# A change to a kernel

A Trainium2 kernel in raw Bass. Each change is traced through the code before it is run; then its result is given, and at the end why.

## The inputs

From the reference program:

~~~python
kernel_name = 'mk_seq_postln_d1_jaxref_r8_e00cc0'
~~~

The reference program's inputs, by name, type and shape:

~~~text
L0_attn_hidden_states: float32 [16, 256, 128]
L0_attn_in_w_cls: float32 [384, 128]
L0_attn_in_b_cls: float32 [384]
L0_attn_out_w_cls: float32 [128, 128]
L0_attn_out_b_cls: float32 [128]
L0_attn_in_w_loc: float32 [384, 128]
L0_attn_in_b_loc: float32 [384]
L0_attn_out_w_loc: float32 [128, 128]
L0_attn_out_b_loc: float32 [128]
L0_ffn_gate_w: float32 [64, 128]
L0_ffn_gate_bias: float32 [64]
L0_ffn_We_gate: float32 [64, 128, 64]
L0_ffn_We_up: float32 [64, 128, 64]
L0_ffn_We_down: float32 [64, 64, 128]
L0_ffn_Ws_gate: float32 [128, 64]
L0_ffn_Ws_up: float32 [128, 64]
L0_ffn_Ws_down: float32 [64, 128]
~~~

## The kernel

This version passes the check below. Parts that the changes do not touch are left out, as marked.

~~~python
import numpy as np
import concourse.bass as bass
from concourse import mybir
from contextlib import ExitStack
P = 128
BATCH, SEQ, E = 16, 256, 128
HEADS, DH, WIN = 16, 8, 16
NG, GH = 4, 4
TOK = BATCH * SEQ
NT = SEQ // P
QT = P - 2 * WIN
QN = [QT, QT, SEQ - 2 * QT]
NW = len(QN)
XW = QT * (NW - 1) + P
EXP, F, TOPK, NGRP, TOPG = 64, 64, 8, 8, 4
GS = EXP // NGRP
NPAIR = EXP // 2 + 1
QUARTERS = 4
QTOK = TOK // QUARTERS
SUB = 512
NSUB = QTOK // SUB
NEG = -1e30
EPS = 1e-5
ROUTE_SCALE = 2.5
SM_SCALE = 1.0 / float(np.sqrt(DH))
C_ID = 0
C_MQ = C_ID + P
C_MT = C_MQ + NW * P
C_SELM = C_MT + NW * QT
C_HEAD = C_SELM + NG * P
C_J = C_HEAD + HEADS
C_TOK = C_J + EXP + 2
C_C = C_TOK + NT * P
C_N = C_C + 3
B_QK, B_V, B_O, B_N = 0, 8 * P, 9 * P, 10 * P
W_QK = 0
W_V = W_QK + 8 * P
W_O, W_OC, W_QC, W_KC, W_VC = (W_V + P * n for n in range(1, 6))
W_G = W_VC + P
W_BQC, W_BKC, W_BVC = W_G + EXP, W_G + EXP + 1, W_G + EXP + 2
W_N = W_BVC + 1
def build(nc, x, wsmall, brows, gbias, wexp, consts, out):
    f32, f32r, bf16 = mybir.dt.float32, mybir.dt.float32r, mybir.dt.bfloat16
    ALU, ACT, AX = mybir.AluOpType, mybir.ActivationFunctionType, mybir.AxisListType
    ctx = ExitStack()
    with ctx:
        def sb(name, shape, dt=f32):
            return ctx.enter_context(nc.sbuf_tensor(name, shape, dt))
        def sem(name):
            return ctx.enter_context(nc.semaphore(name))
        def hold(eng):
            eng.sem_inc(holds, 1)
# ... lines 53 to 77 left out
        QB = sb("QB", [P, 2, NG, SEQ], f32r)
        KP = sb("KP", [P, 2, NG, XW], f32r)
        V = sb("V", [P, 2, NW, HEADS, 32])
# ... lines 81 to 126 left out
        wl = sb("wl", [P, 3, 3, P], f32r)
        wsel = sb("wsel", [P, 3, 2, F], f32r)
        SG, SU, H = (V[:].rearrange("p i w h c -> p (i w h c)")[:, NSUB * SUB * n:NSUB * SUB * (n + 1)]
                     .rearrange("p (s n) -> p s n", s=NSUB) for n in range(3))
        hh = sb("hh", [P, 3, NSUB, SUB], f32r)
        hl = sb("hl", [P, 3, NSUB, SUB], f32r)
        YT = sb("YT", [P, NSUB, SUB])
# ... lines 134 to 136 left out
        ymv = sb("ymv", [P, 4, 2])
        yve = sb("yve", [P, 4])
        yrs = sb("yrs", [P, 4])
        yo = sb("yo", [P, NSUB, 4, E])
        bank = [ctx.enter_context(nc.psum_tensor(f"bank{n}", [P, 512], f32)) for n in range(8)]
        bkF, bkB = bank[0], bank[1]
        S_bk, ST_bk = bank[2:4], bank[4:6]
        bkT, bkC = bank[6], bank[7]
        bkTb = bkT[:].bitcast(bf16)
        G_bk, U_bk, W_bk, Y_bk = bank[0:2], bank[2:4], bank[4:6], bank[6:8]
        ld_c, ld_x, ld_r, cst_ok, pool_c = sem("ld_c"), sem("ld_x"), sem("ld_r"), sem("cst_ok"), sem("pool_c")
        xfree = sem("xfree")
        xT_ps, xT_sb = sem("xT_ps"), sem("xT_sb")
        qk_ps, qk_hi, qk_sb = sem("qk_ps"), sem("qk_hi"), sem("qk_sb")
        v_ps, v_sb = sem("v_ps"), sem("v_sb")
        cu_s, cr_s = sem("cu_s"), sem("cr_s")
        s_ps, smax, m_ps, m_sb = sem("s_ps"), sem("smax"), sem("m_ps"), sem("m_sb")
        st_ps, expd, pv_ps, cn, cT_ps = sem("st_ps"), sem("expd"), sem("pv_ps"), sem("cn"), sem("cT_ps")
        b_ps = sem("b_ps")
# ... lines 156 to 158 left out
        o_ps, dveq, var_s, pw_s, x1_s = sem("o_ps"), sem("dveq"), sem("var_s"), sem("pw_s"), sem("x1_s")
        x1T_ps, x1T_sb, g_ps, th_s, wc_s, w_ps, wT_s = (sem(n) for n in (
            "x1T_ps", "x1T_sb", "g_ps", "th_s", "wc_s", "w_ps", "wT_s"))
        x1c_s, x1l_s = sem("x1c_s"), sem("x1l_s")
        holds = sem("holds")
        yq = sem("yq")
        ld_w, wh_s, wl_s, wsel_s = sem("ld_w"), sem("wh_s"), sem("wl_s"), sem("wsel_s")
        g_ps2, u_ps, w_b, sg_s, su_s, h_s, hh_s, hl_s, y_ps = (sem(n) for n in (
            "g_ps2", "u_ps", "w_b", "sg_s", "su_s", "h_s", "hh_s", "hl_s", "y_ps"))
        yT_s, yt_ps, yrr, yvar, ypw, yo_s, st_o = (sem(n) for n in (
            "yT_s", "yt_ps", "yrr", "yvar", "ypw", "yo_s", "st_o"))
        block = ctx.enter_context(nc.Block())
        NQ = 4
        NS = NW * GH
        TRIOS = NPAIR // 3
        ATQ, BKQ = 10, 17
        @block.sync
        def _(sp):
            sp.dma_start(cst[:], consts).then_inc(ld_c, 16)
            sp.dma_start(wts[:], wsmall).then_inc(ld_c, 16)
            sp.dma_start(brow[:], brows).then_inc(ld_c, 16)
            sp.dma_start(gb[:], gbias.partition_broadcast(P)).then_inc(ld_c, 16)
            xv = x.rearrange("(b t p) e -> b p t e", t=NT, p=P)
            def load_x(b, u):
                sp.dma_start(xin[:, u], xv[b]).then_inc(ld_x, 16)
            def load_residual(b):
                sp.wait_ge(xfree, b + 1)
                hold(sp)
                sp.dma_start(xres[:], xv[b]).then_inc(ld_r, 16)
            load_x(0, 0)
            sp.wait_ge(ld_x, 16)
            load_x(1, 1)
            load_residual(0)
            with sp.Fori(0, BATCH // 2 - 1) as i:
                for u in range(2):
                    sp.wait_ge(clsV, 14 * i + 7 * u + 6)
                    hold(sp)
                    load_x(2 * i + 2 + u, u)
                    load_residual(2 * i + 1 + u)
            load_residual(BATCH - 1)
            def load(j, n, pair):
                sp.wait_ge(wl_s, n)
                hold(sp)
                sp.wait_ge(ld_w, 16 * n)
                hold(sp)
                sp.dma_start(wraw[:, (j + 1) % 3], wexp[pair]).then_inc(ld_w, 16)
            ov = out.rearrange("(q t p) e -> q p t e", t=SUB // P, p=P)
            sp.dma_start(wraw[:, 0], wexp[0]).then_inc(ld_w, 16)
            def store(q, s):
                i = NSUB * q + s - NSUB
                sp.wait_ge(yo_s, i + 1)
                hold(sp)
                sp.wait_ge(st_o, 16 * i + 32)
                hold(sp)
                sp.dma_start(ov[i], yo[:, s]).then_inc(st_o, 16)
            def load_trio(q, k, stores):
                for j in range(3):
                    load(j, q * NPAIR + 3 * k + j + 1, 3 * k + j + 1)
                    if stores and j < NSUB:
                        store(q, j)
            with sp.Fori(0, TRIOS) as k:
                load_trio(0, k, False)
            with sp.Fori(1, QUARTERS) as q:
                load_trio(q, 0, False)
                load_trio(q, 1, True)
                with sp.Fori(2, TRIOS) as k:
                    load_trio(q, k, False)
            for s in range(NSUB):
                store(QUARTERS, s)
            sp.wait_ge(st_o, 16 * QUARTERS * NSUB + 32)
        @block.gpsimd
        def _(pool):
# ... lines 231 to 234 left out
            pool.memset(negmb[:], 0.0).then_inc(pool_c, 1)
            pool.memset(gtop[:], 3e38).then_inc(pool_c, 1)
            pool.memset(ctxT[:], 0.0).then_inc(pool_c, 1)
            pool.memset(cpad[:], 0.0).then_inc(pool_c, 1)
            pool.memset(neg_half[:], -0.5).then_inc(pool_c, 1)
            pool.sem_inc(x1c_s, 1)
            pool.wait_ge(pool_c, 9)
            pool.memset(V[:, :, :, :, DH:DH + 1], 1.0).then_inc(pool_c, 1)
            pool.wait_ge(pool_c, 10)
            with pool.Fori(0, BATCH) as b:
                pool.wait_ge(var_s, b + 1)
                pool.tensor_tensor(rstd[:], veps[:], neg_half[:, 0:NT], ALU.pow).then_inc(pw_s, 1)
                pool.wait_ge(x1_s, b + 1)
                pool.tensor_copy(x1_all[:, bass.ds(NT * b, NT), :], x1t[:]).then_inc(x1c_s, 1)
                pool.wait_ge(x1T_sb, 2 * b + 2)
                pool.tensor_tensor(x1Tl[:, bass.ds(SEQ * b, SEQ)], x1Tf[:],
                                   x1Th[:, bass.ds(SEQ * b, SEQ)].bitcast(f32),
                                   ALU.subtract).then_inc(x1l_s, 1)
                pool.wait_ge(wr_s, b + 1)
                pool.tensor_tensor(wn[:], wun[:], wrec[:].unsqueeze(2).broadcast_to((P, NT, EXP)),
                                   ALU.mult).then_inc(poolq, 1)
                pool.wait_ge(poolq, 3 * b + 1)
                hold(pool)
                pool.tensor_scalar(wn[:], wn[:], ROUTE_SCALE, None, ALU.mult).then_inc(poolq, 1)
                pool.wait_ge(poolq, 3 * b + 2)
                hold(pool)
                pool.tensor_copy(wcat[:, :, 0], wn[:]).then_inc(poolq, 1)
                pool.wait_ge(poolq, 3 * b + 3)
                pool.tensor_tensor(wcat[:, :, 1], wn[:], wcat[:, :, 0].bitcast(f32), ALU.subtract).then_inc(wc_s, 1)
            def low_part(j, n):
                pool.wait_ge(wh_s, n + 1)
                pool.tensor_tensor(wl[:, j], wraw[:, j], wh[:, j].bitcast(f32), ALU.subtract).then_inc(wl_s, 1)
            def low_hidden(j, s, n):
                pool.wait_ge(hh_s, NSUB * n + s + 1)
                pool.tensor_tensor(hl[:, j, s], H[:, s], hh[:, j, s].bitcast(f32),
                                   ALU.subtract).then_inc(hl_s, 1)
            pool.sem_inc(wl_s, 2)
            pool.sem_inc(hl_s, 2)
            low_part(0, 0)
            def trio(q, k, tail, start=False):
                for j in range(3):
                    n = q * NPAIR + 3 * k + j
                    if not (start and j == 0):
                        low_hidden((j + 2) % 3, 1, n - 1)
                    low_part((j + 1) % 3, n + 1)
                    low_hidden(j, 0, n)
                    if tail and j > 0:
                        inverse_out(q, j - 1)
            def inverse_out(q, s):
                pool.wait_ge(yvar, NSUB * q + s - NSUB + 1)
                pool.tensor_tensor(yrs[:], yve[:], neg_half[:], ALU.pow).then_inc(ypw, 1)
            trio(0, 0, False, True)
            with pool.Fori(1, TRIOS) as k:
                trio(0, k, False)
            with pool.Fori(1, QUARTERS) as q:
                trio(q, 0, True)
                with pool.Fori(1, TRIOS) as k:
                    trio(q, k, False)
            low_hidden(2, 1, QUARTERS * NPAIR - 1)
            for s in range(NSUB):
                inverse_out(QUARTERS, s)
        @block.scalar
        def _(act):
# ... lines 298 to 303 left out
            act.activation(brow_h[:], brow[:], ACT.Copy).then_inc(cst_ok, 1)
            act.preload_act_table(ACT.Exp)
            act.sem_inc(expd, 2)
            act.sem_inc(cu_s, 1)
            act.sem_inc(cr_s, 1)
            act.sem_inc(th_s, 1)
            act.sem_inc(wT_s, 1)
            act.sem_inc(v_sb, 1)
            def x_rows(b, u):
                act.wait_ge(xT_ps, b + 1)
                act.activation(xT[:, u, WIN:WIN + SEQ], bkF[:, 0:SEQ], ACT.Copy).then_inc(xT_sb, 1)
            def high(b, k):
                act.wait_ge(qk_ps, NQ * b + k + 1)
                act.activation(hi4[:], bkF[:], ACT.Copy).then_inc(qk_hi, 1)
            def values(b, u):
                act.wait_ge(v_ps, b + 1)
                act.activation(V[:, u, :, :, 0:DH],
                               bkF[:, 0:NW * P].rearrange("p (w h d) -> p w h d", w=NW, h=HEADS),
                               ACT.Copy).then_inc(v_sb, 1)
            def max_row(b, t):
                act.wait_ge(m_ps, NW * b + t + 1)
                act.activation(negmT[:, 0:QN[t]], bkTb[:, 0:QN[t]], ACT.Copy).then_inc(m_sb, 1)
            def exps(b, t, groups=range(GH)):
                for r in groups:
                    act.wait_ge(st_ps, NS * b + GH * t + r + 1)
                    act.activation(Pe[:, r, :, 0:QN[t]],
                                   ST_bk[r % 2][:, 0:NG * QN[t]].rearrange("p (g q) -> p g q", g=NG),
                                   ACT.Exp, scale=SM_SCALE).then_inc(expd, 1)
            def context(b, t):
                act.wait_ge(pv_ps, NW * b + t + 1)
                act.activation(cu[:, 0:NG * QN[t]], bkC[:, 0:NG * QN[t]], ACT.Copy).then_inc(cu_s, 1)
            def ctx_rows(b, t):
                act.wait_ge(cT_ps, NW * b + t + 1)
                lo = 1 if t == 0 else 0
                act.activation(ctxT[:, QT * t + lo:QT * t + QN[t]], bkT[:, lo:QN[t]],
                               ACT.Copy).then_inc(cr_s, 1)
            def x1_rows(b):
                act.wait_ge(x1T_ps, b + 1)
                act.activation(x1Tf[:], bkB[:, 0:SEQ], ACT.Copy).then_inc(x1T_sb, 1)
                act.activation(x1Th[:, bass.ds(SEQ * b, SEQ)], bkB[:, 0:SEQ], ACT.Copy).then_inc(x1T_sb, 1)
            def gate_tanh(b):
                act.wait_ge(g_ps, b + 1)
                act.activation(th[:].rearrange("p j e -> p (j e)"), bkB[:, 0:NT * EXP], ACT.Tanh,
                               scale=0.5).then_inc(th_s, 1)
            def route_rows(b):
                act.wait_ge(w_ps, b + 1)
                act.activation(wT_all[:, bass.ds(SEQ * b, SEQ)], bkB[:, 0:SEQ], ACT.Copy).then_inc(wT_s, 1)
            def batch(b, u, back, front):
                max_row(b, 0)
                if front:
                    x_rows(b + 1, 1 - u)
                exps(b, 0, range(0, 2))
                if front:
                    high(b + 1, 0)
                exps(b, 0, range(2, GH))
                max_row(b, 1)
                if back:
                    x1_rows(b - 1)
                    gate_tanh(b - 1)
                act.wait_ge(clsP, 6 * b + 1)
                act.activation(cq[:], bkB[:, 0:1], ACT.Identity, bias=wts[:, W_BQC:W_BQC + 1]).then_inc(clsA, 1)
                context(b, 0)
                exps(b, 1)
                act.wait_ge(clsV, 7 * b + 3)
                act.activation(ca[:], bkB[0:HEADS, 0:SEQ], ACT.Exp, bias=cmax[:, 1:2], scale=SM_SCALE,
                               accum_out=csum[:, 0:1]).then_inc(clsA, 1)
                if front:
                    high(b + 1, 1)
                context(b, 1)
                ctx_rows(b, 0)
                max_row(b, 2)
                if front:
                    high(b + 1, 2)
                exps(b, 2, range(0, 2))
                if front:
                    high(b + 1, 3)
                exps(b, 2, range(2, GH))
                ctx_rows(b, 1)
                if front:
                    values(b + 1, 1 - u)
                context(b, 2)
                ctx_rows(b, 2)
                if back:
                    route_rows(b - 1)
            x_rows(0, 0)
            for k in range(NQ):
                high(0, k)
            values(0, 0)
            batch(0, 0, False, True)
            with act.Fori(0, BATCH // 2 - 1) as i:
                batch(2 * i + 1, 1, True, True)
                batch(2 * i + 2, 0, True, True)
            batch(BATCH - 1, 1, True, False)
            x1_rows(BATCH - 1)
            gate_tanh(BATCH - 1)
            route_rows(BATCH - 1)
            act.preload_act_table(ACT.Silu)
            act.sem_inc(sg_s, 2)
            act.sem_inc(yT_s, 2)
            def high_part(j, n):
                act.wait_ge(ld_w, 16 * n + 16)
                act.wait_ge(y_ps, NSUB * n + 1)
                act.activation(wh[:, j], wraw[:, j], ACT.Copy).then_inc(wh_s, 1)
            def hidden(s, n):
                act.wait_ge(g_ps2, NSUB * n + s + 1)
                act.wait_ge(su_s, NSUB * n + s + 1)
                act.activation(SG[:, s], G_bk[s][:], ACT.Silu).then_inc(sg_s, 1)
            def high_hidden(j, s, n):
                act.wait_ge(h_s, NSUB * n + s + 3)
                act.activation(hh[:, j, s], H[:, s], ACT.Copy).then_inc(hh_s, 1)
            high_part(0, 0)
            def out_rows(q, s):
                act.wait_ge(y_ps, NSUB * q * NPAIR + s + 4)
                act.activation(YT[:, s], Y_bk[s][:], ACT.Copy).then_inc(yT_s, 1)
            def trio(q, k, tail, start=False):
                for j in range(3):
                    n = q * NPAIR + 3 * k + j
                    hidden(0, n)
                    if tail and j == 0:
                        out_rows(q, 0)
                    if not (start and j == 0):
                        high_hidden((j + 2) % 3, 1, n - 1)
                    high_part((j + 1) % 3, n + 1)
                    hidden(1, n)
                    if tail and j == 0:
                        out_rows(q, 1)
                    high_hidden(j, 0, n)
            trio(0, 0, False, True)
            with act.Fori(1, TRIOS) as k:
                trio(0, k, False)
            with act.Fori(1, QUARTERS) as q:
                trio(q, 0, True)
                with act.Fori(1, TRIOS) as k:
                    trio(q, k, False)
            high_hidden(2, 1, QUARTERS * NPAIR - 1)
            for s in range(NSUB):
                out_rows(QUARTERS, s)
        @block.vector
        def _(dve):
            links = {}
            def link(ins, base, chain):
                links[chain] += 1
                ins.then_inc(chain, 1)
                dve.wait_ge(chain, base + links[chain])
            dve.wait_ge(cst_ok, 6)
            dve.scalar_tensor_tensor(brow_r[:], brow_h[:].bitcast(f32), c_b[0:4], brow[:],
                                     ALU.mult, ALU.add).then_inc(cst_ok, 1)
            dve.wait_ge(pool_c, 10)
            dve.sem_inc(smax, 2)
            dve.sem_inc(cn, 1)
            dve.sem_inc(xfree, 1)
            def rows_of(b, k, u):
                dve.wait_ge(qk_hi, NQ * b + k + 1)
                g = 2 * (k % 2)
                dst, c = (QB[:, u, g:g + 2, :], c_q) if k < 2 else (KP[:, u, g:g + 2, WIN:WIN + SEQ], c_k)
                dve.scalar_tensor_tensor(dst, hi4[:].bitcast(f32).rearrange("p (a s) -> p a s", a=2), c,
                                         bkF[:].rearrange("p (a s) -> p a s", a=2),
                                         ALU.mult, ALU.add).then_inc(qk_sb, 1)
            def maxima(b, t, groups=range(GH)):
                n = QN[t]
# ... lines 464 to 473 left out
            def normalise(b, t):
                n = QN[t]
                cv = bkT[0:n, :].rearrange("p (g r c) -> p g r c", g=NG, r=GH)
                dve.wait_ge(b_ps, NW * b + t + 1)
                link(dve.reciprocal(rec[0:n], cv[:, :, :, DH]), ATQ * b, dveq)
                dve.tensor_tensor(ctxn[0:n], cv[:, :, :, 0:DH],
                                  rec[0:n].unsqueeze(3).broadcast_to((n, NG, GH, DH)), ALU.mult).then_inc(cn, 1)
            def residual(b):
                base = BKQ * b
                dve.wait_ge(o_ps, b + 1)
                dve.wait_ge(ld_r, 16 * b + 16)
                dve.tensor_tensor(rr[:].rearrange("p j e -> p (j e)"), bkB[:, 0:NT * E],
                                  xres[:].rearrange("p j e -> p (j e)"), ALU.add).then_inc(xfree, 1)
                dve.wait_ge(xfree, b + 2)
                for j in range(NT):
                    last = dve.bn_stats(st6[:, j], rr[:, j])
                link(last, base, backq)
                hold(dve)
                for j in range(NT):
                    last = dve.bn_aggr(mv[:, j], st6[:, j])
                link(last, base, backq)
                dve.tensor_scalar(veps[:], mv[:, :, 1], EPS, None, ALU.add).then_inc(var_s, 1)
            def norm1(b):
                dve.wait_ge(pw_s, b + 1)
                dve.wait_ge(x1c_s, b + 1)
                for j in range(NT):
                    last = dve.tensor_scalar(x1t[:, j], rr[:, j], mv[:, j, 0:1], rstd[:, j:j + 1],
                                             ALU.subtract, ALU.mult)
                last.then_inc(x1_s, 1)
            def group_sums(b):
                base = BKQ * b
                dve.wait_ge(th_s, b + 2)
# ... lines 506 to 512 left out
                link(dve.tensor_tensor(gs[:], g8[:, :, :, 0], g8[:, :, :, 1], ALU.add), base, backq)
            def keep_groups(b):
                base = BKQ * b
                hold(dve)
# ... lines 517 to 525 left out
                link(dve.scalar_tensor_tensor(msk[:].rearrange("p j (a s) -> p j a s", a=NGRP),
                                              gout[:].unsqueeze(3).broadcast_to((P, NT, NGRP, GS)), NEG,
                                              sc[:].rearrange("p j (a s) -> p j a s", a=NGRP),
                                              ALU.mult, ALU.add), base, backq)
            def top_experts(b):
                base = BKQ * b
                hold(dve)
# ... lines 533 to 540 left out
                link(dve.tensor_tensor(wun[:], sg[:], sel[:], ALU.mult), base, backq)
            def inverse_sums(b):
                base = BKQ * b
                link(dve.reduce_sum(wsum[:], wun[:], AX.X), base, backq)
                link(dve.tensor_scalar(wsum[:], wsum[:], 1e-20, None, ALU.add), base, backq)
                dve.reciprocal(wrec[:], wsum[:]).then_inc(wr_s, 1)
            def cls_max(b):
                dve.wait_ge(clsP, 6 * b + 3)
                link(dve.tensor_reduce(cmax[:, 0:1], bkB[0:HEADS, 0:SEQ], AX.X, ALU.max, negate=True), ATQ * b, dveq)
                dve.tensor_scalar(cmax[:, 1:2], cmax[:, 0:1], SM_SCALE, None, ALU.mult).then_inc(clsV, 1)
            def cls_probs(b):
                dve.wait_ge(clsA, 2 * b + 2)
                link(dve.reciprocal(csum[:, 1:2], csum[:, 0:1]), ATQ * b, dveq)
                dve.tensor_scalar(ca[:], ca[:], csum[:, 1:2], None, ALU.mult).then_inc(clsV, 1)
            def cls_ctx(b):
                dve.wait_ge(clsP, 6 * b + 6)
                link(dve.tensor_tensor(cmm[:], bkB[:, 0:HEADS], head_mask, ALU.mult), ATQ * b, dveq)
                link(dve.reduce_sum(cctx[:], cmm[:], AX.X), ATQ * b, dveq)
                dve.tensor_tensor(cpad[:, 0:1], cctx[:], wts[:, W_BVC:W_BVC + 1], ALU.add).then_inc(clsV, 1)
            def cls_copy(b, k, dst, cols):
                dve.wait_ge(clsP, 6 * b + k)
                dve.tensor_copy(dst, bkB[:, 0:cols]).then_inc(clsV, 1)
            def batch(b, u, back, front):
                links[dveq] = links[backq] = 0
                maxima(b, 0, range(2, GH))
                maxima(b, 1)
                if back:
                    residual(b - 1)
                    norm1(b - 1)
                if front:
                    rows_of(b + 1, 0, 1 - u)
                maxima(b, 2)
                dve.wait_ge(clsA, 2 * b + 1)
                dve.tensor_scalar(qblk[:], head_mask, cq[:, 0:1], None, ALU.mult).then_inc(clsV, 1)
                if back:
                    group_sums(b - 1)
                cls_copy(b, 2, cqt[:], HEADS)
                normalise(b, 0)
                cls_max(b)
                cls_probs(b)
                if front:
                    rows_of(b + 1, 1, 1 - u)
                if back:
                    keep_groups(b - 1)
                cls_copy(b, 4, cat[:].rearrange("p j h -> p (j h)"), NT * HEADS)
                if front:
                    rows_of(b + 1, 2, 1 - u)
                cls_copy(b, 5, cxb[:], HEADS)
                normalise(b, 1)
                if back:
                    top_experts(b - 1)
                if front:
                    rows_of(b + 1, 3, 1 - u)
                if back:
                    inverse_sums(b - 1)
                cls_ctx(b)
                if front:
                    maxima(b + 1, 0, range(0, 2))
                normalise(b, 2)
                assert links[dveq] == ATQ and links[backq] in (0, BKQ), links
            for k in range(NQ):
                rows_of(0, k, 0)
            maxima(0, 0, range(0, 2))
            batch(0, 0, False, True)
            with dve.Fori(0, BATCH // 2 - 1) as i:
                batch(2 * i + 1, 1, True, True)
                batch(2 * i + 2, 0, True, True)
            batch(BATCH - 1, 1, True, False)
            links[backq] = 0
            for part in (residual, norm1, group_sums, keep_groups, top_experts, inverse_sums):
                part(BATCH - 1)
            dve.wait_ge(x1c_s, BATCH + 1)
            dve.sem_inc(su_s, 2)
            dve.sem_inc(h_s, 2)
            dve.sem_inc(yrr, 2)
            dve.sem_inc(st_o, 32)
            def hidden(s, n, routed):
                c = NSUB * n + s
                dve.wait_ge(sg_s, c + 3)
                dve.wait_ge(u_ps, c + 1)
                dve.tensor_tensor(SU[:, s], SG[:, s], U_bk[s][:], ALU.mult).then_inc(su_s, 1)
                dve.wait_ge(su_s, c + 3)
                dve.wait_ge(hl_s, c + 1)
                if routed is None:
                    dve.tensor_copy(H[:, s], SU[:, s]).then_inc(h_s, 1)
                else:
                    dve.wait_ge(w_b, routed + s + 1)
                    dve.tensor_tensor(H[:, s], SU[:, s], W_bk[s][:], ALU.mult).then_inc(h_s, 1)
            YL = 2
            def select(j, pair):
                dve.tensor_copy(wsel[:, (j + 1) % 3], jsel[:, bass.ds(2 * pair, 2)].unsqueeze(2)
                                .broadcast_to((P, 2, F))).then_inc(wsel_s, 1)
            def add_x1(q, s):
                i = NSUB * q + s - NSUB
                dve.wait_ge(yt_ps, i + 1)
                dve.tensor_tensor(yr[:, s], W_bk[s][:].rearrange("p (t e) -> p t e", e=E),
                                  x1_all[:, bass.ds((SUB // P) * i, SUB // P), :], ALU.add).then_inc(yrr, 1)
            def statistics(q, s):
# ... lines 639 to 649 left out
            def finish(q, s):
                i = NSUB * q + s - NSUB
                dve.wait_ge(ypw, i + 1)
                dve.wait_ge(st_o, 16 * i + 16)
                for t in range(SUB // P):
                    last = dve.tensor_scalar(yo[:, s, t], yr[:, s, t], ymv[:, t, 0:1], yrs[:, t:t + 1],
                                             ALU.subtract, ALU.mult)
                last.then_inc(yo_s, 1)
                dve.wait_ge(yo_s, i + 1)
                hold(dve)
            def quarter(q, tail):
                for s in range(NSUB):
                    hidden(s, q * NPAIR, None)
                    if s == 0:
                        select(0, 0)
                if tail:
                    for s in range(NSUB):
                        add_x1(q, s)
                for j in (1, 2):
                    for s in range(NSUB):
                        hidden(s, q * NPAIR + j, q * NSUB * (NPAIR - 1) + NSUB * (j - 1))
                        if s == 0:
                            select(j, j)
                        if tail:
                            (statistics, finish)[s](q, j - 1)
                with dve.Fori(1, TRIOS) as k:
                    for j in range(3):
                        for s in range(NSUB):
                            hidden(s, q * NPAIR + 3 * k + j,
                                   q * NSUB * (NPAIR - 1) + NSUB * 3 * (k - 1) + NSUB * (j + 2))
                            if s == 0:
                                select(j, 3 * k + j)
            quarter(0, False)
            with dve.Fori(1, QUARTERS) as q:
                quarter(q, True)
            for s in range(NSUB):
                add_x1(QUARTERS, s)
            for s in range(NSUB):
                statistics(QUARTERS, s)
                finish(QUARTERS, s)
        @block.tensor
        def _(pe):
            def mm(o, a, b_, first, last):
                return pe.matmul(o, a, b_, start=first, stop=last)
            pe.wait_ge(cst_ok, 7)
            pe.wait_ge(pool_c, 10)
            def x_rows(b, u):
                pe.wait_ge(ld_x, 16 * b + 16)
                pe.wait_ge(v_sb, b + 1)
                for j in range(NT):
                    last = pe.transpose(bkF[:, P * j:P * (j + 1)], xin[:, u, j], ident)
                last.then_inc(xT_ps, 1)
            def project(b, u, k):
                if k == 0:
                    pe.wait_ge(xT_sb, b + 1)
                else:
                    pe.wait_ge(qk_sb, NQ * b + k)
                for m in range(2):
# ... lines 708 to 712 left out
            def values(b, u):
                pe.wait_ge(qk_sb, NQ * b + NQ)
                for t in range(NW):
                    o = bkF[:, P * t:P * (t + 1)]
                    mm(o, ones_r[:, 0:P], brow_r[0:2, B_V:B_V + P], True, False)
                    last = mm(o, xT[:, u, QT * t:QT * t + P], wts[:, W_V:W_V + P], False, True)
                last.then_inc(v_ps, 1)
# ... lines 720 to 732 left out
            def max_rows(b, t):
                n = QN[t]
                pe.wait_ge(mb_s, NW * b + t + 1)
                if t != 1:
                    pe.wait_ge(cr_s, NW * b + (1 if t == 0 else 2))
                hold(pe)
                pe.transpose(bkTb[:, 0:n], negmb[0:n].rearrange("p r c -> p (r c)"),
# ... lines 740 to 777 left out
            def ctx_t(b, t):
                n = QN[t]
                pe.wait_ge(cn, NW * b + t + 2)
                hold(pe)
                pe.transpose(bkT[:, 0:n], ctxn[0:n].rearrange("p g r d -> p (g r d)"),
                             ident[0:n, 0:n]).then_inc(cT_ps, 1)
            def out_proj(b):
                pe.wait_ge(cr_s, NW * (b + 1) + 1)
                pe.wait_ge(clsV, 7 * b + 7)
                pe.wait_ge(wT_s, b + 1)
                for j in range(NT):
                    o = bkB[:, P * j:P * (j + 1)]
                    mm(o, tok_r[:, j], brow_r[:, B_O:B_O + P], True, False)
                    if j == 0:
                        mm(o, cpad[:], wts[:, W_OC:W_OC + P], False, False)
                    last = mm(o, ctxT[:, P * j:P * (j + 1)], wts[:, W_O:W_O + P], False, True)
                last.then_inc(o_ps, 1)
            def x1_rows(b):
                pe.wait_ge(x1_s, b + 1)
                for j in range(NT):
                    last = pe.transpose(bkB[:, P * j:P * (j + 1)], x1t[:, j], ident)
                last.then_inc(x1T_ps, 1)
            def gate(b):
                pe.wait_ge(x1T_sb, 2 * b + 2)
                for j in range(NT):
                    last = mm(bkB[:, EXP * j:EXP * (j + 1)], x1Tf[:, P * j:P * (j + 1)],
                              wts[:, W_G:W_G + EXP], True, True)
                last.then_inc(g_ps, 1)
            def route_rows(b, cls):
                pe.wait_ge(wc_s, b + 1)
                if cls:
                    pe.wait_ge(clsV, 7 * b + 14)
                for j in range(NT):
                    last = pe.transpose(bkB[:, P * j:P * (j + 1)],
                                        wcat[:, j].bitcast(f32).rearrange("p a e -> p (a e)"), ident)
                last.then_inc(w_ps, 1)
            def cls_q(b, u):
                pe.wait_ge(th_s, b + 1)
                mm(bkB[:, 0:1], wts[:, W_QC:W_QC + P], xT[:, u, WIN:WIN + 1], True, True).then_inc(clsP, 1)
            def cls_qk(b):
                pe.wait_ge(clsV, 7 * b + 1)
                mm(bkB[:, 0:HEADS], wts[:, W_KC:W_KC + P], qblk[:], True, True).then_inc(clsP, 1)
            def cls_scores(b, u):
                pe.wait_ge(clsV, 7 * b + 2)
                mm(bkB[0:HEADS, 0:SEQ], cqt[:], xT[:, u, WIN:WIN + SEQ], True, False)
                mm(bkB[0:HEADS, 0:SEQ], qblk[:], wts[:, W_BKC:W_BKC + 1].broadcast_to((P, SEQ)),
                   False, True).then_inc(clsP, 1)
            def cls_t(b):
                pe.wait_ge(clsV, 7 * b + 4)
                hold(pe)
                for j in range(NT):
                    last = pe.transpose(bkB[:, HEADS * j:HEADS * (j + 1)], ca[:, P * j:P * (j + 1)],
                                        ident[0:HEADS, 0:HEADS])
                last.then_inc(clsP, 1)
            def cls_mean(b, u):
                pe.wait_ge(clsV, 7 * b + 5)
                for j in range(NT):
                    last = mm(bkB[:, 0:HEADS], xin[:, u, j], cat[:, j], j == 0, j == NT - 1)
                last.then_inc(clsP, 1)
            def cls_ctx(b):
                pe.wait_ge(clsV, 7 * b + 6)
                mm(bkB[:, 0:HEADS], wts[:, W_VC:W_VC + P], cxb[:], True, True).then_inc(clsP, 1)
            def batch(b, u, back, front):
                scores(b, u, 1, range(0, 2))
                if back:
                    out_proj(b - 1)
                max_rows(b, 0)
                scores(b, u, 1, range(2, GH))
                if front:
                    x_rows(b + 1, 1 - u)
                scores_t(b, u, 0, range(0, 2))
                if front:
                    project(b + 1, 1 - u, 0)
                scores_t(b, u, 0, range(2, GH))
                max_rows(b, 1)
                if back:
                    x1_rows(b - 1)
                scores(b, u, 2, range(0, 2))
                if back:
                    gate(b - 1)
                scores(b, u, 2, range(2, GH))
                cls_q(b, u)
                pv(b, u, 0)
                scores_t(b, u, 1, range(0, 2))
                cls_qk(b)
                by_queries(b, 0)
                scores_t(b, u, 1, range(2, GH))
                cls_scores(b, u)
                if front:
                    project(b + 1, 1 - u, 1)
                pv(b, u, 1)
                ctx_t(b, 0)
                cls_t(b)
                if front:
                    project(b + 1, 1 - u, 2)
                max_rows(b, 2)
                cls_mean(b, u)
                by_queries(b, 1)
                scores_t(b, u, 2, range(0, 2))
                if front:
                    project(b + 1, 1 - u, 3)
                scores_t(b, u, 2, range(2, GH))
                ctx_t(b, 1)
                cls_ctx(b)
                if front:
                    values(b + 1, 1 - u)
                pv(b, u, 2)
                if front:
                    scores(b + 1, 1 - u, 0, range(0, 2))
                by_queries(b, 2)
                if front:
                    scores(b + 1, 1 - u, 0, range(2, GH))
                ctx_t(b, 2)
                if back:
                    route_rows(b - 1, True)
            x_rows(0, 0)
            for k in range(NQ):
                project(0, 0, k)
            values(0, 0)
            scores(0, 0, 0)
            batch(0, 0, False, True)
            with pe.Fori(0, BATCH // 2 - 1) as i:
                batch(2 * i + 1, 1, True, True)
                batch(2 * i + 2, 0, True, True)
            batch(BATCH - 1, 1, True, False)
            out_proj(BATCH - 1)
            x1_rows(BATCH - 1)
            gate(BATCH - 1)
            route_rows(BATCH - 1, False)
            pe.wait_ge(wT_s, BATCH + 1)
            pe.wait_ge(x1l_s, BATCH)
            pe.wait_ge(smax, NS * BATCH + 2)
            pe.wait_ge(cn, NW * BATCH + 1)
            pe.sem_inc(y_ps, 5)
            def gate_up(j, s, q, n):
                c = NSUB * n + s
                xs = bass.ds(QTOK * q + SUB * s, SUB)
                pe.wait_ge(sg_s, c + 1)
                if s == 0:
                    pe.wait_ge(wl_s, n + 3)
                mm(G_bk[s][:], wh[:, j, 0], x1Th[:, xs], True, False)
                mm(G_bk[s][:], wh[:, j, 0], x1Tl[:, xs], False, False)
                mm(G_bk[s][:], wl[:, j, 0], x1Th[:, xs], False, True).then_inc(g_ps2, 1)
                pe.wait_ge(su_s, c + 1)
                mm(U_bk[s][:], wh[:, j, 1], x1Th[:, xs], True, False)
                mm(U_bk[s][:], wh[:, j, 1], x1Tl[:, xs], False, False)
                mm(U_bk[s][:], wl[:, j, 1], x1Th[:, xs], False, True).then_inc(u_ps, 1)
            def shares(j, s, q, n, tail):
                pe.wait_ge(h_s, NSUB * n + s + 1)
                if s == 0:
                    pe.wait_ge(wsel_s, n)
                if tail:
                    pe.wait_ge(yrr, NSUB * q + s + 1)
                mm(W_bk[s][:], wsel[:, j].rearrange("p a f -> p (a f)"),
                   wT_all[:, bass.ds(QTOK * q + SUB * s, SUB)], True, True).then_inc(w_b, 1)
            def down(j, s, q, n, first, last):
                c = NSUB * n + s
                if first:
                    pe.wait_ge(yT_s, NSUB * q + s + 1)
                pe.wait_ge(hh_s, c + 1)
                mm(Y_bk[s][:], wh[:, j, 2], hh[:, j, s], first, False)
                mm(Y_bk[s][:], wl[:, j, 2], hh[:, j, s], False, False)
                pe.wait_ge(hl_s, c + 3)
                mm(Y_bk[s][:], wh[:, j, 2], hl[:, j, s], False, last).then_inc(y_ps, 1)
            def by_tokens(q, s):
                pe.wait_ge(yT_s, NSUB * q + s + 1)
                pe.wait_ge(h_s, NSUB * NPAIR * q + s + 1)
                for t in range(SUB // P):
                    last = pe.transpose(W_bk[s][:, P * t:P * (t + 1)], YT[:, s, P * t:P * (t + 1)], ident)
                last.then_inc(yt_ps, 1)
            def quarter(q, tail):
                n0 = q * NPAIR
                for s in range(NSUB):
                    gate_up(0, s, q, n0)
                    if tail:
                        down(2, s, q, n0 - 1, False, True)
                if tail:
                    by_tokens(q, 0)
                for j in (1, 2):
                    for s in range(NSUB):
                        gate_up(j, s, q, n0 + j)
                        if tail and j == 1 and s == 0:
                            by_tokens(q, 1)
                        shares(j, s, q, n0 + j, tail and j == 1)
                        down(j - 1, s, q, n0 + j - 1, j == 1, False)
                with pe.Fori(1, TRIOS) as k:
                    for j in range(3):
                        n = q * NPAIR + 3 * k + j
                        for s in range(NSUB):
                            gate_up(j, s, q, n)
                            shares(j, s, q, n, False)
                            down((j + 2) % 3, s, q, n - 1, False, False)
            quarter(0, False)
            with pe.Fori(1, QUARTERS) as q:
                quarter(q, True)
            for s in range(NSUB):
                down(2, s, QUARTERS, QUARTERS * NPAIR - 1, False, True)
            for s in range(NSUB):
                by_tokens(QUARTERS, s)
def layouts(a):
    def f(n):
        return np.ascontiguousarray(np.asarray(a[n]))
# ... lines 980 to 983 left out
    br = np.zeros((4, B_N), np.float32)
    for part in range(2):
        for g in range(NG):
            for r in range(GH):
                h = NG * g + r
                rows = slice(part * e + DH * h, part * e + DH * (h + 1))
                for c in range(3):
                    at = P * (NG * part + g) + 32 * r + DH * c
                    ws[:, W_QK + at:W_QK + at + DH] = wl_[rows].T
                    br[0:2, B_QK + at:B_QK + at + DH] = bl[rows]
# ... lines 994 to 1003 left out
    br[2:4, B_O:B_O + P] = f("L0_attn_out_b_cls")
    we = np.zeros((NPAIR + 1, P, 3, P), np.float32)
    for at in (0, NPAIR):
        we[at, :, 0, :F], we[at, :, 1, :F], we[at, :F, 2] = f("L0_ffn_Ws_gate"), f("L0_ffn_Ws_up"), f("L0_ffn_Ws_down")
    for i, n in enumerate(("L0_ffn_We_gate", "L0_ffn_We_up")):
        we[1:NPAIR, :, i] = f(n).reshape(EXP // 2, 2, P, F).transpose(0, 2, 1, 3).reshape(EXP // 2, P, P)
    we[1:NPAIR, :, 2] = f("L0_ffn_We_down").reshape(EXP // 2, P, P)
    return {"x": f("L0_attn_hidden_states").reshape(TOK, E), "wsmall": ws, "brows": br,
            "gbias": f("L0_ffn_gate_bias"), "wexp": we, "consts": constants()}
# ... lines 1013 to 1036 left out
def kernel(**inputs):
# ... lines 1038 to 1041 left out
    args = [nc.dram_tensor(f"in_{n}", a.shape, mybir.dt.float32, kind="ExternalInput").ap()
            for n, a in arrays.items()]
    args.append(nc.dram_tensor("out_0", (TOK, E), mybir.dt.float32, kind="ExternalOutput").ap())
# ... lines 1045 to 1048 left out
~~~

## The check

Each version is built for the chip and then run in the instruction-level simulator with its race detector on. The run must end, and the outputs must be finite and agree with the reference within bounds. A version can fail by a data race, a semaphore race, a deadlock, NaN or inf, wrong values, a read of memory that it has not written, or a refusal by the build. The simulator fills memory that was never written with NaN and refuses most reads of bytes that still belong to an earlier tile.

## Change 1, to the kernel above

~~~diff
--- before.py
+++ after.py
@@ -143,7 +143,7 @@
         S_bk, ST_bk = bank[2:4], bank[4:6]
         bkT, bkC = bank[6], bank[7]
         bkTb = bkT[:].bitcast(bf16)
-        G_bk, U_bk, W_bk, Y_bk = bank[0:2], bank[2:4], bank[4:6], bank[6:8]
+        G_bk, U_bk, W_bk, Y_bk = (bank[0], bank[2]), (bank[3], bank[4]), (bank[5], bkB), bank[6:8]
         ld_c, ld_x, ld_r, cst_ok, pool_c = sem("ld_c"), sem("ld_x"), sem("ld_r"), sem("cst_ok"), sem("pool_c")
         xfree = sem("xfree")
         xT_ps, xT_sb = sem("xT_ps"), sem("xT_sb")
@@ -241,15 +241,17 @@
             pool.wait_ge(pool_c, 9)
             pool.memset(V[:, :, :, :, DH:DH + 1], 1.0).then_inc(pool_c, 1)
             pool.wait_ge(pool_c, 10)
-            with pool.Fori(0, BATCH) as b:
+            def layernorm1(b):
                 pool.wait_ge(var_s, b + 1)
                 pool.tensor_tensor(rstd[:], veps[:], neg_half[:, 0:NT], ALU.pow).then_inc(pw_s, 1)
                 pool.wait_ge(x1_s, b + 1)
                 pool.tensor_copy(x1_all[:, bass.ds(NT * b, NT), :], x1t[:]).then_inc(x1c_s, 1)
+            def low_x1(b):
                 pool.wait_ge(x1T_sb, 2 * b + 2)
                 pool.tensor_tensor(x1Tl[:, bass.ds(SEQ * b, SEQ)], x1Tf[:],
                                    x1Th[:, bass.ds(SEQ * b, SEQ)].bitcast(f32),
                                    ALU.subtract).then_inc(x1l_s, 1)
+            def expert_shares(b):
                 pool.wait_ge(wr_s, b + 1)
                 pool.tensor_tensor(wn[:], wun[:], wrec[:].unsqueeze(2).broadcast_to((P, NT, EXP)),
                                    ALU.mult).then_inc(poolq, 1)
@@ -268,16 +270,25 @@
                 pool.wait_ge(hh_s, NSUB * n + s + 1)
                 pool.tensor_tensor(hl[:, j, s], H[:, s], hh[:, j, s].bitcast(f32),
                                    ALU.subtract).then_inc(hl_s, 1)
+            with pool.Fori(0, BATCH - 1) as b:
+                layernorm1(b)
+                low_x1(b)
+                expert_shares(b)
             pool.sem_inc(wl_s, 2)
             pool.sem_inc(hl_s, 2)
             low_part(0, 0)
+            layernorm1(BATCH - 1)
             def trio(q, k, tail, start=False):
                 for j in range(3):
                     n = q * NPAIR + 3 * k + j
                     if not (start and j == 0):
                         low_hidden((j + 2) % 3, 1, n - 1)
                     low_part((j + 1) % 3, n + 1)
+                    if start and j == 2:
+                        expert_shares(BATCH - 1)
                     low_hidden(j, 0, n)
+                    if start and j == 0:
+                        low_x1(BATCH - 1)
                     if tail and j > 0:
                         inverse_out(q, j - 1)
             def inverse_out(q, s):
@@ -393,17 +404,15 @@
             with act.Fori(0, BATCH // 2 - 1) as i:
                 batch(2 * i + 1, 1, True, True)
                 batch(2 * i + 2, 0, True, True)
-            batch(BATCH - 1, 1, True, False)
-            x1_rows(BATCH - 1)
-            gate_tanh(BATCH - 1)
-            route_rows(BATCH - 1)
-            act.preload_act_table(ACT.Silu)
-            act.sem_inc(sg_s, 2)
-            act.sem_inc(yT_s, 2)
             def high_part(j, n):
                 act.wait_ge(ld_w, 16 * n + 16)
                 act.wait_ge(y_ps, NSUB * n + 1)
                 act.activation(wh[:, j], wraw[:, j], ACT.Copy).then_inc(wh_s, 1)
+            high_part(0, 0)
+            batch(BATCH - 1, 1, True, False)
+            act.preload_act_table(ACT.Silu)
+            act.sem_inc(sg_s, 2)
+            act.sem_inc(yT_s, 2)
             def hidden(s, n):
                 act.wait_ge(g_ps2, NSUB * n + s + 1)
                 act.wait_ge(su_s, NSUB * n + s + 1)
@@ -411,11 +420,10 @@
             def high_hidden(j, s, n):
                 act.wait_ge(h_s, NSUB * n + s + 3)
                 act.activation(hh[:, j, s], H[:, s], ACT.Copy).then_inc(hh_s, 1)
-            high_part(0, 0)
             def out_rows(q, s):
                 act.wait_ge(y_ps, NSUB * q * NPAIR + s + 4)
                 act.activation(YT[:, s], Y_bk[s][:], ACT.Copy).then_inc(yT_s, 1)
-            def trio(q, k, tail, start=False):
+            def trio(q, k, tail, start=False, route=False):
                 for j in range(3):
                     n = q * NPAIR + 3 * k + j
                     hidden(0, n)
@@ -425,11 +433,16 @@
                         high_hidden((j + 2) % 3, 1, n - 1)
                     high_part((j + 1) % 3, n + 1)
                     hidden(1, n)
+                    if start and j < 2:
+                        (x1_rows, gate_tanh)[j](BATCH - 1)
                     if tail and j == 0:
                         out_rows(q, 1)
                     high_hidden(j, 0, n)
-            trio(0, 0, False, True)
-            with act.Fori(1, TRIOS) as k:
+                    if route and j == 0:
+                        route_rows(BATCH - 1)
+            trio(0, 0, False, start=True)
+            trio(0, 1, False, route=True)
+            with act.Fori(2, TRIOS) as k:
                 trio(0, k, False)
             with act.Fori(1, QUARTERS) as q:
                 trio(q, 0, True)
@@ -607,14 +620,12 @@
                 batch(2 * i + 2, 0, True, True)
             batch(BATCH - 1, 1, True, False)
             links[backq] = 0
-            for part in (residual, norm1, group_sums, keep_groups, top_experts, inverse_sums):
-                part(BATCH - 1)
-            dve.wait_ge(x1c_s, BATCH + 1)
+            residual(BATCH - 1)
             dve.sem_inc(su_s, 2)
             dve.sem_inc(h_s, 2)
             dve.sem_inc(yrr, 2)
             dve.sem_inc(st_o, 32)
-            def hidden(s, n, routed):
+            def hidden(s, n, routed, alone=False):
                 c = NSUB * n + s
                 dve.wait_ge(sg_s, c + 3)
                 dve.wait_ge(u_ps, c + 1)
@@ -625,7 +636,7 @@
                     dve.tensor_copy(H[:, s], SU[:, s]).then_inc(h_s, 1)
                 else:
                     dve.wait_ge(w_b, routed + s + 1)
-                    dve.tensor_tensor(H[:, s], SU[:, s], W_bk[s][:], ALU.mult).then_inc(h_s, 1)
+                    dve.tensor_tensor(H[:, s], SU[:, s], W_bk[0 if alone else s][:], ALU.mult).then_inc(h_s, 1)
             YL = 2
             def select(j, pair):
                 dve.tensor_copy(wsel[:, (j + 1) % 3], jsel[:, bass.ds(2 * pair, 2)].unsqueeze(2)
@@ -657,7 +668,16 @@
                 last.then_inc(yo_s, 1)
                 dve.wait_ge(yo_s, i + 1)
                 hold(dve)
+            def trio(q, k, alone):
+                for j in range(3):
+                    for s in range(NSUB):
+                        hidden(s, q * NPAIR + 3 * k + j,
+                               q * NSUB * (NPAIR - 1) + NSUB * 3 * (k - 1) + NSUB * (j + 2), alone)
+                        if s == 0:
+                            select(j, 3 * k + j)
             def quarter(q, tail):
+                if not tail:
+                    norm1(BATCH - 1)
                 for s in range(NSUB):
                     hidden(s, q * NPAIR, None)
                     if s == 0:
@@ -667,18 +687,18 @@
                         add_x1(q, s)
                 for j in (1, 2):
                     for s in range(NSUB):
-                        hidden(s, q * NPAIR + j, q * NSUB * (NPAIR - 1) + NSUB * (j - 1))
+                        hidden(s, q * NPAIR + j, q * NSUB * (NPAIR - 1) + NSUB * (j - 1), not tail)
                         if s == 0:
                             select(j, j)
+                        if not tail:
+                            for part in (((), (group_sums,)), ((keep_groups, top_experts, inverse_sums), ()))[j - 1][s]:
+                                part(BATCH - 1)
                         if tail:
                             (statistics, finish)[s](q, j - 1)
-                with dve.Fori(1, TRIOS) as k:
-                    for j in range(3):
-                        for s in range(NSUB):
-                            hidden(s, q * NPAIR + 3 * k + j,
-                                   q * NSUB * (NPAIR - 1) + NSUB * 3 * (k - 1) + NSUB * (j + 2))
-                            if s == 0:
-                                select(j, 3 * k + j)
+                if not tail:
+                    trio(q, 1, True)
+                with dve.Fori(1 if tail else 2, TRIOS) as k:
+                    trio(q, k, False)
             quarter(0, False)
             with dve.Fori(1, QUARTERS) as q:
                 quarter(q, True)
@@ -691,6 +711,7 @@
         def _(pe):
             def mm(o, a, b_, first, last):
                 return pe.matmul(o, a, b_, start=first, stop=last)
+            pe.sem_inc(y_ps, 5)
             pe.wait_ge(cst_ok, 7)
             pe.wait_ge(pool_c, 10)
             def x_rows(b, u):
@@ -901,14 +922,10 @@
                 batch(2 * i + 2, 0, True, True)
             batch(BATCH - 1, 1, True, False)
             out_proj(BATCH - 1)
-            x1_rows(BATCH - 1)
-            gate(BATCH - 1)
-            route_rows(BATCH - 1, False)
-            pe.wait_ge(wT_s, BATCH + 1)
-            pe.wait_ge(x1l_s, BATCH)
+            pe.wait_ge(x1l_s, BATCH // QUARTERS)
+            pe.wait_ge(wT_s, BATCH)
             pe.wait_ge(smax, NS * BATCH + 2)
             pe.wait_ge(cn, NW * BATCH + 1)
-            pe.sem_inc(y_ps, 5)
             def gate_up(j, s, q, n):
                 c = NSUB * n + s
                 xs = bass.ds(QTOK * q + SUB * s, SUB)
@@ -922,13 +939,14 @@
                 mm(U_bk[s][:], wh[:, j, 1], x1Th[:, xs], True, False)
                 mm(U_bk[s][:], wh[:, j, 1], x1Tl[:, xs], False, False)
                 mm(U_bk[s][:], wl[:, j, 1], x1Th[:, xs], False, True).then_inc(u_ps, 1)
-            def shares(j, s, q, n, tail):
-                pe.wait_ge(h_s, NSUB * n + s + 1)
+            def shares(j, s, q, n, tail, alone=False):
+                o = W_bk[0] if alone else W_bk[s]
+                pe.wait_ge(h_s, NSUB * n + s + (2 if alone else 1))
                 if s == 0:
                     pe.wait_ge(wsel_s, n)
                 if tail:
                     pe.wait_ge(yrr, NSUB * q + s + 1)
-                mm(W_bk[s][:], wsel[:, j].rearrange("p a f -> p (a f)"),
+                mm(o[:], wsel[:, j].rearrange("p a f -> p (a f)"),
                    wT_all[:, bass.ds(QTOK * q + SUB * s, SUB)], True, True).then_inc(w_b, 1)
             def down(j, s, q, n, first, last):
                 c = NSUB * n + s
@@ -945,6 +963,15 @@
                 for t in range(SUB // P):
                     last = pe.transpose(W_bk[s][:, P * t:P * (t + 1)], YT[:, s, P * t:P * (t + 1)], ident)
                 last.then_inc(yt_ps, 1)
+            def trio(q, k, alone):
+                for j in range(3):
+                    n = q * NPAIR + 3 * k + j
+                    for s in range(NSUB):
+                        gate_up(j, s, q, n)
+                        shares(j, s, q, n, False, alone)
+                        down((j + 2) % 3, s, q, n - 1, False, False)
+                    if alone and j == 0:
+                        route_rows(BATCH - 1, False)
             def quarter(q, tail):
                 n0 = q * NPAIR
                 for s in range(NSUB):
@@ -953,20 +980,24 @@
                         down(2, s, q, n0 - 1, False, True)
                 if tail:
                     by_tokens(q, 0)
+                else:
+                    x1_rows(BATCH - 1)
                 for j in (1, 2):
                     for s in range(NSUB):
                         gate_up(j, s, q, n0 + j)
                         if tail and j == 1 and s == 0:
                             by_tokens(q, 1)
-                        shares(j, s, q, n0 + j, tail and j == 1)
+                        shares(j, s, q, n0 + j, tail and j == 1, not tail)
+                        if not tail and j == 1 and s == 0:
+                            gate(BATCH - 1)
                         down(j - 1, s, q, n0 + j - 1, j == 1, False)
-                with pe.Fori(1, TRIOS) as k:
-                    for j in range(3):
-                        n = q * NPAIR + 3 * k + j
-                        for s in range(NSUB):
-                            gate_up(j, s, q, n)
-                            shares(j, s, q, n, False)
-                            down((j + 2) % 3, s, q, n - 1, False, False)
+                if not tail:
+                    trio(q, 1, True)
+                    pe.wait_ge(h_s, NSUB * (n0 + 6) + 2)
+                    pe.wait_ge(wT_s, BATCH + 1)
+                    pe.wait_ge(x1l_s, BATCH)
+                with pe.Fori(1 if tail else 2, TRIOS) as k:
+                    trio(q, k, False)
             quarter(0, False)
             with pe.Fori(1, QUARTERS) as q:
                 quarter(q, True)
~~~

### Trace

1. The diff, hunk by hunk.
- Banks: G becomes banks 0 and 2, U 3 and 4, W bank 5 and bkB (bank 1). Y stays 6 and 7.
- Pool: the batch body is split into three functions. The loop covers batches 0..14, and batch 15's parts move after `low_part(0, 0)` and into the first trio.
- Scalar: `high_part(0, 0)` moves ahead of `batch(15)`. `x1_rows`, `gate_tanh` and `route_rows` of batch 15 move into trios 0 and 1 of quarter 0.
- Vector: only `residual(15)` stays before the increments of `su_s`, `h_s`, `yrr` and `st_o`. The rest moves into `quarter(0)`, the wait `x1c_s >= 17` goes, and H reads `W_bk[0]` while `alone`.
- Tensor: `y_ps += 5` moves to the start, and the waits become `x1l_s >= 4` and `wT_s >= 16`. `shares` gets `alone`, and the last batch's transposes and gate move into quarter 0. Three waits follow trio 1.

2. Can Scalar's early `high_part(0, 0)` hang? It waits `ld_w >= 16` and `y_ps >= 1`. The second is met by the increment at PE's start. The first load of `wraw` follows `load_residual(15)`, which waits `xfree >= 16`, that is `residual(14)` inside Vector's `batch(15)`. That needs `maxima(15, 0)` groups 2..3, `maxima(15, 1)` and `o_ps >= 15`. PE's `batch(15)` issues scores, then `out_proj(14)` (`cr_s >= 46`, `clsV >= 105`, `wT_s >= 15`: all products of batch 14), then `max_rows(15, 0)` (`mb_s >= 46`, `cr_s >= 46`), then the remaining scores. In the printed lines none of these waits for Scalar's `batch(15)`. The insides of `maxima` and `scores` are left out and not guessed. `ld_r >= 240` needs only `xfree >= 15`. The chain ends without a cycle.

3. Pool start. `wl_s` gets 2 after batch 14, so SP loads pairs 1 and 2 at `wl_s >= 1` and `>= 2` into slots 1 and 2. Pair 3 into slot 0 waits `wl_s >= 3`, which is `low_part(0, 0)`. That keeps the slot rule. `wraw` and `wh` are now written during batch 15; their declarations are left out, so an overlay with attention data cannot be judged. `wl`, `hh`, `hl` and `wsel` are own tensors.

4. PE entry to quarter 0. It reads x1Th and x1Tl columns 0..1023, batches 0..3. `x1l_s >= 4` covers x1Tl, and Pool's own wait `x1T_sb >= 2b+2` covers x1Th. `wT_all` there is covered by `wT_s >= 16` (1 + 15). Banks: bkF was last read by Scalar `values` and Vector `rows_of`, before the batch 15 scores. Banks 2 and 3 are covered by `smax >= 194`, and bank 6 by `cr_s >= 49` in `out_proj(15)`. Banks 4, 5 and 7 rest on the pv chain behind `cn >= 49`, whose inner lines are left out. `out_proj(15)`'s result in bank 1 is not overwritten by gate_up.

5. Do SG, SU and H, which overlay V, hit a live V? SG sits in u=0, last used in batch 14. SU and H reach u=1, used by `pv(15, ...)`. Vector writes SU after `u_ps`, and matmuls complete in program order, so pv is over.

6. norm1(15): `pw_s >= 16` comes from Pool's `layernorm1(15)` and `x1c_s >= 16` is 1 + 15. Pool then waits `x1_s >= 16`, which norm1 gives. PE `x1_rows(15)` writes bkB after `x1_s >= 16`, hence after `residual(15)` read it. Scalar rewrites x1Tf; `low_x1(14)` is earlier in every Q7 core than the pw instruction whose completion norm1 awaited, and `gate(14)` is earlier on PE. Closed.

7. Trio 0 by hand. PE: gate_up n0 s0, s1 (`sg_s >= 1, 2`, `su_s >= 1, 2`, preset 2), x1_rows, gate_up(1,0) with `wl_s >= 4`, shares, gate, down. Scalar: hidden 0, high_part(1,1) (`y_ps >= 3`), hidden 1, x1_rows, high_hidden(0,0,0). Its x1_rows needs only PE's x1_rows, which does not need Scalar again. PE `gate(15)` waits `x1T_sb >= 32`, which also frees bkB. Scalar's `gate_tanh` waits `g_ps >= 16`, after shares(1,0), whose `h_s >= 4` is H0 and H1. Vector group_sums waits `th_s >= 17` after H3. H3 needs `hl_s >= 4` from Pool's low_hidden(0,1,0), behind `low_x1(15)` whose x1T_sb is already met.

8. Pool's expert_shares(15) stands between low_part(0,3) and low_hidden(2,0,2). low_part(0,3) needs `wh_s >= 4`, so `y_ps >= 7`: both downs of n0, which need `hl_s >= 3, 4`. Vector reaches inverse_sums after H4, which needs `hl_s >= 5` (low_hidden(1,0,1), earlier on Pool) and `w_b >= 3` (`h_s >= 6`, H3). H5 needs `hl_s >= 6`, low_hidden(1,1,1), also earlier. H6 needs low_hidden(2,0,2), released by `wr_s`. No cycle.

9. The single bank W[0]. Chunk c gives `h_s = c + 3`; `shares` waits `c + 2`, so H(c-1) has been read out before the overwrite. Vector reads `W_bk[0]` for n = 1..5, PE writes it for n = 1..5: trio 0's j = 1, 2 and trio 1 on both. `w_b` at n=3, s=0: `0 + 0 + 4 + 1 = 5`, and four shares preceded it. `wsel_s >= 1` at n=1 is select(0,0). Matching.

10. route_rows(15) on PE after n=3 waits `wc_s >= 16`, which follows `th_s >= 17`, so the gate result was read. Scalar waits `w_ps >= 16` after high_hidden(0,0,3). PE on the way needs `h_s >= 9` (H6), `hl_s >= 8` (low_hidden(2,1,2)) and hh_s 6, all earlier on their queues. The order holds. wcat's old reader, PE's route_rows(14), precedes the `u_ps` that Vector awaited.

11. Switch at k=2: `h_s >= 14` is H11 (n=5, s=1), so bank 5 is free; `wT_s >= 17` is Scalar's last read of bkB; `x1l_s >= 16` covers later quarters. After that the usual `h_s >= 2n+s+1` separates two banks.

12. Removed `x1c_s >= 17`: add_x1 reads x1_all. Vector's later `hl_s >= 3` is a Pool increment issued after the copy of batch 15, so that read stays ordered. The backq links of batch 15 count on from residual through inverse_sums in tracing order; the reset precedes residual.

13. Activation tables: Tanh now runs after the Silu preload. The Trainium skill's ScalarE page says a missing function gives garbage, but that the back end places a load before each activation that needs one. The explicit preload is only an early load, so values should hold.

14. Weighing. No printed line yields a cycle or an unordered pair. The riskiest new access is PE's first write of W[1] = bkB at k=2, closed by `pe.wait_ge(wT_s, BATCH + 1)`. Next is the early high_part, closed by step 2. Residual doubt: the unseen declarations of `wh` and `wraw`, the waits in `maxima` and `scores`, and the Tanh load. The forecast is a pass.

Verdict before the run: it passes the check (chance of passing: 84 in 100).

### Result

The version passed the check.

## Why change 1 passed

A near version failed with a data race:

~~~text
PsumBankConflict: PSUM bank conflict (core 0): PE WRITE(bank5) and the earlier DVE READ(bank5) both use PSUM bank 5, partitions 0-31, and nothing orders them: the earlier instruction is DVE instruction #1328 and engine PE is only synchronized with DVE instructions through #1326.
Prior Instruction I-2321 : DVE TensorTensor wait:S[w_b]>=4 out=[dt.float32@V_set+2560:[[3072, 128], [1, 512]]] in=[dt.float32@V_set+1536:[[3072, 128], [1, 512]], dt.float32@bank5_set:[[512, 128], [1, 512]]] op=AluOpType.mult  update:S[h_s]++1
[cut]
~~~

From that version to this one (the hunks that bear on the fault; 2 others are left out):

~~~diff
--- before.py
+++ after.py
@@ -668,4 +669,11 @@
                 dve.wait_ge(yo_s, i + 1)
                 hold(dve)
+            def trio(q, k, alone):
+                for j in range(3):
+                    for s in range(NSUB):
+                        hidden(s, q * NPAIR + 3 * k + j,
+                               q * NSUB * (NPAIR - 1) + NSUB * 3 * (k - 1) + NSUB * (j + 2), alone)
+                        if s == 0:
+                            select(j, 3 * k + j)
             def quarter(q, tail):
                 if not tail:
@@ -688,11 +696,8 @@
                         if tail:
                             (statistics, finish)[s](q, j - 1)
-                with dve.Fori(1, TRIOS) as k:
-                    for j in range(3):
-                        for s in range(NSUB):
-                            hidden(s, q * NPAIR + 3 * k + j,
-                                   q * NSUB * (NPAIR - 1) + NSUB * 3 * (k - 1) + NSUB * (j + 2))
-                            if s == 0:
-                                select(j, 3 * k + j)
+                if not tail:
+                    trio(q, 1, True)
+                with dve.Fori(1 if tail else 2, TRIOS) as k:
+                    trio(q, k, False)
             quarter(0, False)
             with dve.Fori(1, QUARTERS) as q:
@@ -959,4 +964,13 @@
                     last = pe.transpose(W_bk[s][:, P * t:P * (t + 1)], YT[:, s, P * t:P * (t + 1)], ident)
                 last.then_inc(yt_ps, 1)
+            def trio(q, k, alone):
+                for j in range(3):
+                    n = q * NPAIR + 3 * k + j
+                    for s in range(NSUB):
+                        gate_up(j, s, q, n)
+                        shares(j, s, q, n, False, alone)
+                        down((j + 2) % 3, s, q, n - 1, False, False)
+                    if alone and j == 0:
+                        route_rows(BATCH - 1, False)
             def quarter(q, tail):
                 n0 = q * NPAIR
@@ -979,14 +993,10 @@
                         down(j - 1, s, q, n0 + j - 1, j == 1, False)
                 if not tail:
-                    route_rows(BATCH - 1, False)
+                    trio(q, 1, True)
+                    pe.wait_ge(h_s, NSUB * (n0 + 6) + 2)
                     pe.wait_ge(wT_s, BATCH + 1)
                     pe.wait_ge(x1l_s, BATCH)
-                with pe.Fori(1, TRIOS) as k:
-                    for j in range(3):
-                        n = q * NPAIR + 3 * k + j
-                        for s in range(NSUB):
-                            gate_up(j, s, q, n)
-                            shares(j, s, q, n, False)
-                            down((j + 2) % 3, s, q, n - 1, False, False)
+                with pe.Fori(1 if tail else 2, TRIOS) as k:
+                    trio(q, k, False)
             quarter(0, False)
             with pe.Fori(1, QUARTERS) as q:
~~~

The change makes bank 5 (`W_bk[0]`) the only share bank for n = 1..5 while `bkB` still serves batch 15, then returns to two banks. The easiest place to break is that return. H of chunk c raises `h_s` to c + 3. A two-bank `shares` waits `NSUB * n + s + 1` = c + 1, which covers only H(c-2). That is sound when neighbours use different banks, but not when the previous chunk also read bank 5.

The near version returned at n = 3 with only the waits on `wT_s` and `x1l_s`. The blamed read waits `w_b` >= 4 and writes the second half of H, so it is H5 (n = 2, s = 1), which raises `h_s` to 8. The PE write is likely `shares` at n = 3, s = 0, which waited for 7, that is H4.

The passing version runs trio 1 with `alone`, so that `shares` waits 8. Before k = 2, `pe.wait_ge(h_s, NSUB * (n0 + 6) + 2)` asks for 14, which is H11. The chunk's own wait of 13 would give only H10.

The rule of ordering by bank comes from the message and the Trainium skill's PSUM page. The counts come from the code.

The trace in hindsight. The forecast was right. Steps 9 and 11 decided it: `h_s` = c + 3, an `alone` wait of c + 2, and 14 = H11 at the return. The near version already read bank 5 alone at n = 2; it lacked the `alone` wait at n = 3 and the `h_s` wait before the return to two banks. The last step ranks the `bkB` write, closed by `wT_s`, as riskiest; the break shown by the near run was bank 5, which step 11 had closed.

Steps 2, 3 and 4 rested partly on left-out lines (`maxima`, `scores`, declarations of `wh` and `wraw`, the pv chain). The pass settles those for the simulator. Step 13's Tanh after the Silu preload gave accepted values there; its behaviour on the chip was not run.

To carry over. When a double-buffered PSUM bank is temporarily made single, recount the reader's semaphore at the first write after the return to two banks: the ordinary wait reaches two chunks back, while the last single-bank reader is one chunk back.
